# Two-layer graph network: degree-normalised aggregation, then four-head softmax attention over adjacency

A Trainium2 kernel in raw Bass, and a series of changes to it. Each change is traced through the code, then its result is given.

The kernel runs blocks of hand-written engine programs ordered by semaphores, over 26 row tiles taken as 13 pairs and over column blocks of 512 (six full, one of 256). The first layer multiplies a normalised feature matrix, split into high and low halves in `h16`, by a 0/1 adjacency mask, projects it and divides by the degree; a later block normalises again and forms attention scores. The last block walks segments of one column block and one head: ScalarE and VectorE build products in `t_ring`, split them into `hl_ring`, and TensorE accumulates them in `z_ps` and projects them into `o_ps`. Adjacency blocks are loaded into `e_blk`, reduced by a column maximum on GpSimd and exponentiated once per block on ScalarE. Credit memsets raise several semaphores in advance, so that a wait at `g + 1` lets a producer run a fixed number of ring slots ahead.

## The inputs

The reference program's inputs, by name, type and shape:

~~~text
x: float32 [3327, 512]
adj: float32 [3327, 3327]
L0_gnn_W: float32 [512, 512]
L0_gnn_b: float32 [512]
L1_gnn_W: float32 [512, 2048]
L1_gnn_a: float32 [4, 1024, 1]
~~~

## The kernel

This version passes the check below. Parts that the changes do not touch are left out, as marked.

~~~python
from contextlib import ExitStack
import concourse.bass as bass
from concourse import mybir
F32 = mybir.dt.float32
F16 = mybir.dt.float16
ALU = mybir.AluOpType
ACT = mybir.ActivationFunctionType
AX_X = mybir.AxisListType.X
RMAX = bass.bass_isa.ReduceOp.max
N = 3327
P = 128
NT = (N + P - 1) // P
NP = NT * P
LASTP = N - (NT - 1) * P
D = 512
KT = D // P
H = 4
PAIRS = NT // 2
BW = 512
NB = (NP + BW - 1) // BW
FULL = NP // BW
LASTW = NP - FULL * BW
IT = BW // P
EPS = 1e-5
SLOPE = 0.01
HS = 2.0 ** 11
PS = 2.0 ** 15
ZS = 2.0 ** -27
WS = 2.0 ** 15
COEF = 1.0 / (ZS * HS * WS * H)
TINY = 1e-30
LOWEST = -3.0e38
ADJ_RING = 4
A_RING = 2
T_RING = 3
HL_RING = 3
def width(b):
    return BW if not isinstance(b, int) or b < FULL else LASTW
def ring_loop(eng, total, ring, body):
    for slot in range(ring):
        body(slot, slot, 0)
    with eng.Fori(1, total // ring) as turn:
        for slot in range(ring):
            body(turn * ring + slot, slot, turn)
    for slot in range(total % ring):
        body(total // ring * ring + slot, slot, total // ring)
def slot_uses(total, ring, slot):
    return total // ring + (slot < total % ring)
def gnn_kernel(nc, x, adjT, W0, b0, W1, a1, out):
    x1_dram = nc.dram_tensor("x1_dram", (NP, D), F32, kind="Internal").ap()
    rows_dram = nc.dram_tensor("rows_dram", (2 * H + 1, NP), F32, kind="Internal").ap()
# ... lines 52 to 54 left out
    with ExitStack() as ctx:
        def sb(name, size, dt):
            return ctx.enter_context(nc.sbuf_tensor(name, [P, size], dt))
        def sem(name):
            return ctx.enter_context(nc.semaphore(name))
# ... lines 60 to 135 left out
        z_ps = ctx.enter_context(nc.psum_tensor("z_ps", [P, KT, 512], F32))
        o_ps = ctx.enter_context(nc.psum_tensor("o_ps", [P, 3, 512], F32))
        c_ps = ctx.enter_context(nc.psum_tensor("c_ps", [P, 512], F32))
# ... lines 139 to 147 left out
        def ln_scalars(dve, layer):
            nc.vector.tensor_scalar(ve[:], mv3[:, :, 1], EPS, None, ALU.add).then_inc(s_var, 1)
            dve.wait_ge(s_sqrt, layer + 1)
            link(dve, nc.vector.reciprocal(y0[:], sd[:]))
            link(dve, nc.vector.tensor_tensor(y1[:], y0[:], y0[:], ALU.mult))
            link(dve, nc.vector.tensor_tensor(y1[:], y1[:], ve[:], ALU.mult))
            link(dve, nc.vector.tensor_scalar(y1[:], y1[:], -0.5, 1.5, ALU.mult, ALU.add))
            link(dve, nc.vector.scalar_tensor_tensor(out=rs[:], in0=y1[:], scalar=HS, in1=y0[:],
                                                     op0=ALU.mult, op1=ALU.mult))
            nc.vector.scalar_tensor_tensor(out=nb[:], in0=mv3[:, :, 0], scalar=-1.0, in1=rs[:],
                                           op0=ALU.mult, op1=ALU.mult).then_inc(s_ln, 1)
        def ln_sqrt(act, layer):
            act.wait_ge(s_var, layer + 1)
# ... lines 161 to 177 left out
        with nc.Block() as block:
            @block.sync
            def _(sp):
                for c, (t0, t1) in enumerate(chunks):
                    sp.dma_start(xs[:, t0:t1, :], x_t[:, t0:t1, :]).then_inc(x_in[c], 16)
                sp.dma_start(a_bc, a1.rearrange("h (q c) o -> (h q) (c o)", q=2)
                             .partition_broadcast(P)).then_inc(a_in, 16)
                for k in range(KT):
                    sp.dma_start(w_raw[k], W1[k * P:(k + 1) * P, :]).then_inc(w_in[k], 16)
            @block.gpsimd
            def _(pool):
                nc.gpsimd.memset(ident[:], 0.0).then_inc(s_ident0, 1)
                nc.gpsimd.memset(valid[:], 1.0).then_inc(s_ident0, 1)
                pool.wait_ge(s_ident0, 2)
                nc.gpsimd.affine_select(out=ident[:], in_=ident[:], compare_op=ALU.not_equal, fill=1.0,
                                        base=0, pattern=[[-1, P]], channel_multiplier=1).then_inc(s_const, 1)
                nc.gpsimd.affine_select(out=valid[:, NT - 1:NT], in_=valid[:, NT - 1:NT],
                                        compare_op=ALU.is_ge, fill=0.0, base=LASTP - 1, pattern=[[0, 1]],
                                        channel_multiplier=-1).then_inc(s_const, 1)
                pool.wait_ge(s_wmx, 1)
                nc.gpsimd.partition_all_reduce(wmax[:], wmx1[:], P, RMAX).then_inc(s_wmax, 1)
            @block.scalar
            def _(act):
                ln_sqrt(act, 0)
                act.wait_ge(s_ln, 1)
                with act.Fori(0, PAIRS) as p:
                    act.wait_ge(stage_free, p + 1)
                    for u in range(2):
                        t = p * 2 + u
                        nc.scalar.activation(ln0_stage[:, p % 3, u], xs[:, t], ACT.Relu, bias=nb[:, bass.ds(t, 1)],
                                             scale=rs[:, bass.ds(t, 1)]).then_inc(stage_ready, 1)
                for k in range(KT):
                    act.wait_ge(w_scaled, k + 1)
                    nc.scalar.activation(w16[:, 0, k], w_raw[k], ACT.Copy).then_inc(w_hi, 1)
            @block.vector
            def _(dve):
# ... lines 214 to 224 left out
                with dve.Fori(0, PAIRS) as p:
                    dve.wait_ge(stage_ready, p * 2 + 2)
                    nc.vector.tensor_scalar(h16[:, 0, bass.ds(p * 2, 2)], ln0_stage[:, p % 3], 1.0, None,
                                            ALU.mult).then_inc(hi_done, 1)
                    dve.wait_ge(hi_done, p + 1)
                    nc.vector.tensor_tensor(h16[:, 1, bass.ds(p * 2, 2)], ln0_stage[:, p % 3],
                                            h16[:, 0, bass.ds(p * 2, 2)], ALU.subtract).then_inc(stage_free, 1)
                dve.wait_ge(s_const, 2)
                link(dve, nc.vector.tensor_scalar(invalid[:], valid[:, NT - 1:NT], -1.0, 1.0, ALU.mult, ALU.add))
# ... lines 234 to 251 left out
                for k in range(KT):
                    nc.vector.tensor_scalar(w_raw[k], w_raw[k], wsc[:], None, ALU.mult).then_inc(w_scaled, 1)
                for k in range(KT):
                    dve.wait_ge(w_hi, k + 1)
# ... lines 256 to 271 left out
        with nc.Block() as block:
            @block.sync
            def _(sp):
                def load(b, p, slot, turn):
                    W = width(b)
                    g = b * PAIRS + p
                    sp.wait_ge(mx_done, MX0 + 2 * (g - back(slot, turn)) + 2)
                    sp.dma_start(adj_ring[:, slot, :, 0:W],
                                 adj_t[:, bass.ds(p * 2, 2), bass.ds(b * BW, W)]).then_inc(adj_in[slot], 16)
                def back(slot, turn):
                    if isinstance(turn, int) and turn == 0:
                        return 1 if slot == 0 else ADJ_RING + 1
                    return ADJ_RING
                def block_loads(b):
                    for slot in range(ADJ_RING):
                        load(b, slot, slot, 0)
                    with sp.Fori(1, PAIRS // ADJ_RING) as turn:
                        for slot in range(ADJ_RING):
                            load(b, turn * ADJ_RING + slot, slot, turn)
                    load(b, PAIRS - 1, 0, PAIRS // ADJ_RING)
                sp.dma_start(w0_sb, W0.rearrange("(k p) n -> p k n", p=P)).then_inc(w0_in, 16)
                sp.dma_start(b0_bc, b0.partition_broadcast(P)).then_inc(b0_in, 16)
                with sp.Fori(0, FULL) as b:
                    block_loads(b)
                block_loads(FULL)
            @block.vector
            def _(dve):
                link(dve, nc.vector.memset(adj_cnt.bitcast(F32), 0.0))
                nc.vector.memset(adj_max, LOWEST).then_inc(mx_done, MX0)
                def pair(b, p, slot, turn):
                    W = width(b)
                    g = b * PAIRS + p
                    cols = bass.ds(b * BW, W)
                    dve.wait_ge(adj_in[slot], (b * slot_uses(PAIRS, ADJ_RING, slot) + turn + 1) * 16)
                    dve.wait_ge(a_pe, g + 1)
                    dve.wait_ge(a_act, g * 2 + 2)
                    for u in range(2):
                        nc.vector.tensor_scalar(a_ring[:, g % A_RING, u, 0:W], adj_ring[:, slot, u, 0:W], 0.0,
                                                valid[:, bass.ds(p * 2 + u, 1)], ALU.not_equal,
                                                ALU.mult).then_inc(a_ready, 1)
                    for u in range(2):
                        dve.wait_ge(mx_done, g * 2 + MX0 + u)
                        nc.vector.tensor_tensor(adj_max[:, cols], adj_max[:, cols], adj_ring[:, slot, u, 0:W],
                                                ALU.max).then_inc(mx_done, 1)
                        dve.wait_ge(a_ready, g * 2 + u + 1)
                        dve.wait_ge(cnt_done, g * 2 + u + 1)
                        nc.vector.tensor_tensor(adj_cnt[:, cols], adj_cnt[:, cols], a_ring[:, g % A_RING, u, 0:W],
                                                ALU.add).then_inc(cnt_done, 1)
# ... lines 320 to 328 left out
                def evacuate(b):
                    W = width(b)
# ... lines 331 to 344 left out
                nc.vector.memset(credits[:, 4:5], 0.0).then_inc(o0_out, 2)
                nc.vector.memset(credits[:, 5:6], 0.0).then_inc(o0_done, 1)
                dve.wait_ge(b0_in, 16)
                head(0)
# ... lines 349 to 358 left out
            def _(act):
                def block_work(b):
                    W = width(b)
                    Wv = W if W == BW else W - (NP - N)
                    with act.Fori(0, PAIRS) as p:
                        g = b * PAIRS + p
                        for u in range(2):
                            act.wait_ge(a_ready, g * 2 + u + 1)
                            act.wait_ge(a_act, g * 2 + u + 2 * A_RING - 1)
                            nc.scalar.activation(junk[:, u, 0:Wv], a_ring[:, g % A_RING, u, 0:Wv], ACT.Copy,
                                                 accum_out=degp3[:, bass.ds(p * 2 + u, 1), b]).then_inc(a_act, 1)
                    act.wait_ge(o0_done, b * IT + 1)
                    for k in range(KT):
                        if k < KT - 1:
                            act.wait_ge(s0_bank, b * (KT - 1) + k + 1)
                        else:
                            act.wait_ge(a_pe, (b + 1) * PAIRS + A_RING)
                        nc.scalar.activation(s0t[:, k, 0:W], z_ps[:, k, 0:W], ACT.Copy,
                                             scale=1.0 / HS).then_inc(s0_out, 1)
                with act.Fori(0, FULL) as b:
                    block_work(b)
                block_work(FULL)
            @block.tensor
            def _(pe):
                def pair(b, p, first=False, last=False, evacuated=None):
                    W = width(b)
                    g = b * PAIRS + p
                    pe.wait_ge(a_ready, g * 2 + 2)
                    for k in range(KT):
                        if evacuated is not None:
                            pe.wait_ge(s0_out, evacuated * KT + k + 1)
                        for u in range(2):
                            for s in range(2):
                                mm = nc.tensor.matmul(
                                    z_ps[:, k, 0:W], h16[:, s, p * 2 + u, k * P:(k + 1) * P],
                                    a_ring[:, g % A_RING, u, 0:W], start=first and u == 0 and s == 0,
                                    stop=last and u == 1 and s == 1)
                        if k == KT - 1:
                            mm.then_inc(a_pe, 1)
                        elif last:
                            mm.then_inc(s0_bank, 1)
                def project(b):
                    W = width(b)
                    n = W // P
                    pe.wait_ge(cnt_done, (b + 1) * NT + 1)
                    pe.wait_ge(cnt_sb, b + 1)
                    for it in range(n):
                        mm = nc.tensor.matmul(c_ps[:, it:it + 1], adj_cnt[:, bass.ds(b * BW + it * P, P)], ones16[:],
                                              start=True, stop=True)
                    mm.then_inc(cnt_ps, 1)
                    pe.wait_ge(s0_out, (b + 1) * KT)
                    for it in range(n):
                        f = b * IT + it
                        pe.wait_ge(o0_out, f + 1)
                        for k in range(KT):
                            mm = nc.tensor.matmul(o_ps[:, it % 2], s0t[:, k, it * P:(it + 1) * P], w0_sb[:, k],
                                                  start=k == 0, stop=k == KT - 1)
                        mm.then_inc(o0_done, 1)
                pe.wait_ge(w0_in, 16)
                pair(0, 0, first=True)
                with pe.Fori(0, FULL - 1) as b:
                    with pe.Fori(1, PAIRS - 1) as p:
                        pair(b, p)
                    pair(b, PAIRS - 1, last=True)
                    pair(b + 1, 0, first=True, evacuated=b)
                    project(b)
                for b in (FULL - 1, FULL):
                    with pe.Fori(1, PAIRS - 1) as p:
                        pair(b, p)
                    pair(b, PAIRS - 1, last=True)
                    if b < FULL:
                        pair(b + 1, 0, first=True, evacuated=b)
                    project(b)
# ... lines 432 to 454 left out
        NR = 2 * H + 1
        RH = NR * NT // 2
        max_groups = [(t, min(t + IT, NT)) for t in range(0, NT, IT)]
        row_stage = row_reg[:, 0:2 * P].rearrange("p (a i) -> p a i", a=2)
        with nc.Block() as block:
            @block.sync
            def _(sp):
                def load(p, slot, turn):
                    if not (isinstance(turn, int) and turn == 0):
                        sp.wait_ge(x1_ready, p * 2 - 4)
                    sp.dma_start(x_ring[:, slot], x_t[:, bass.ds(p * 2, 2), :]).then_inc(x_in1[slot], 16)
                def store(p):
                    sp.wait_ge(x1_ready, p * 2 + 2)
                    sp.dma_start(x1_t[:, bass.ds(p * 2, 2), :], xs[:, bass.ds(p * 2, 2)]).then_inc(x1_out, 16)
                for p in range(3):
                    load(p, p, 0)
                with sp.Fori(1, PAIRS // 3) as turn:
                    for slot in range(3):
                        load(turn * 3 + slot, slot, turn)
                        store(turn * 3 + slot - 3)
                load(PAIRS - 1, 0, PAIRS // 3)
                for p in range(PAIRS - 4, PAIRS):
                    store(p)
                sp.wait_ge(rt_sb, 2)
                rows_v = rows_dram.rearrange("r (t i) -> (r t) i", i=P)
                for a in range(2):
                    sp.dma_start(rows_v[a * RH:(a + 1) * RH, :], row_stage[0:RH, a]).then_inc(rows_out, 16)
                sp.wait_ge(rows_out, 32)
                sp.wait_ge(x1_out, 16 * PAIRS)
            @block.gpsimd
            def _(pool):
                pool.wait_ge(s_dmx, 1)
                nc.gpsimd.partition_all_reduce(dall[:], dmx[:], P, RMAX).then_inc(s_dall, 1)
            @block.scalar
            def _(act):
                ln_sqrt(act, 1)
                act.wait_ge(s_ln, 2)
                def relu(t, slot):
                    nc.scalar.activation(ln1_stage[:, slot, t % 2], xs[:, t], ACT.Relu, bias=nb[:, bass.ds(t, 1)],
                                         scale=rs[:, bass.ds(t, 1)]).then_inc(st1_ready, 1)
                for t in range(NT + 1):
                    if t < NT:
                        p = t // 2
                        if t % 2 == 0 and p >= 4:
                            act.wait_ge(st1_split, p - 3)
                            act.wait_ge(tr_ps, 2 * (p - 3))
                        relu(t, p % 4)
                    if t > 0:
                        act.wait_ge(tr_ps, t)
                        if t > 6:
                            act.wait_ge(sd_ps, t - 6)
                        nc.scalar.activation(ht_ring[:, (t - 1) % 6], o_ps[:, (t - 1) % 3]
                                             .rearrange("p (k i) -> p k i", k=KT), ACT.Copy).then_inc(tr_sb, 1)
                for h in range(H):
                    act.wait_ge(s_dn, h + 1)
                    for q, f in ((0, 1.0), (1, SLOPE)):
                        nc.scalar.activation(vv4[:, q, h], dn3[:, h], ACT.Exp, scale=f).then_inc(s_vv, 1)
                act.wait_ge(s_uarg, 2 * H)
                nc.scalar.activation(rows[:, 0:2 * H * NT], rows[:, 0:2 * H * NT], ACT.Exp).then_inc(s_uexp, 1)
                for a in range(2):
                    act.wait_ge(rt_ps, a + 1)
                    nc.scalar.activation(row_stage[0:RH, a], o_ps[0:RH, a, 0:P], ACT.Copy).then_inc(rt_sb, 1)
            @block.tensor
            def _(pe):
                for n, (t0, t1) in enumerate(max_groups):
                    if n >= KT:
                        pe.wait_ge(mt_red, n - KT + 1)
                    for t in range(t0, t1):
                        mm = nc.tensor.transpose(z_ps[:, n % KT, (t - t0) * P:(t - t0 + 1) * P],
                                                 adj_max[:, t * P:(t + 1) * P], ident[:])
                    mm.then_inc(mt_ps, 1)
                def scores(t):
                    pe.wait_ge(tr_sb, t + 1)
                    for k in range(KT):
                        mm = nc.tensor.matmul(c_ps[:, t * 2 * H:(t + 1) * 2 * H], ht_ring[:, t % 6, k], wa3[:, k],
                                              start=k == 0, stop=k == KT - 1)
                    mm.then_inc(sd_ps, 1)
                for t in range(NT):
                    pe.wait_ge(st1_ready, t + 1)
                    if t >= 3:
                        pe.wait_ge(tr_sb, t - 2)
                    for k in range(KT):
                        mm = nc.tensor.transpose(o_ps[:, t % 3, k * P:(k + 1) * P],
                                                 ln1_stage[:, (t // 2) % 4, t % 2, k * P:(k + 1) * P], ident[:])
                    mm.then_inc(tr_ps, 1)
                    if t >= 1:
                        scores(t - 1)
                scores(NT - 1)
                pe.wait_ge(s_rows, 1)
                pe.wait_ge(tr_sb, NT)
                for a in range(2):
                    nc.tensor.transpose(o_ps[0:RH, a, 0:P], rows[:, a * RH:(a + 1) * RH],
                                        ident[:]).then_inc(rt_ps, 1)
            @block.vector
            def _(dve):
                link(dve, nc.vector.tensor_reduce(deg[:], degp3, AX_X, ALU.add))
                link(dve, nc.vector.tensor_tensor(deg[:, NT - 1:NT], deg[:, NT - 1:NT], invalid[:], ALU.add))
                link(dve, nc.vector.reciprocal(rdeg[:], deg[:]))
                def x1_pair(p, slot, turn):
                    dve.wait_ge(x_in1[slot], (turn + 1) * 16)
                    for u in range(2):
                        t = p * 2 + u
                        nc.vector.scalar_tensor_tensor(out=xs[:, t], in0=xs[:, t], scalar=rdeg[:, bass.ds(t, 1)],
                                                       in1=x_ring[:, slot, u], op0=ALU.mult,
                                                       op1=ALU.add).then_inc(x1_ready, 1)
                    for u in range(2):
                        t = p * 2 + u
                        dve.wait_ge(x1_ready, t + 1)
                        nc.vector.bn_stats(bst3[:, t], xs[:, t]).then_inc(x1_bst, 1)
                ring_loop(dve, PAIRS, 3, x1_pair)
                dve.wait_ge(x1_bst, NT)
                for t in range(NT):
                    nc.vector.bn_aggr(mv3[:, t], bst3[:, t]).then_inc(s_mv1, 1)
                dve.wait_ge(s_mv1, NT)
                ln_scalars(dve, 1)
                for n, (t0, t1) in enumerate(max_groups):
                    dve.wait_ge(mt_ps, n + 1)
                    nc.vector.tensor_reduce(rows3[:, 2 * H, t0:t1],
                                            z_ps[:, n % KT, 0:(t1 - t0) * P].rearrange("p (t i) -> p t i", i=P),
                                            AX_X, ALU.max).then_inc(mt_red, 1)
                with dve.Fori(0, PAIRS) as p:
                    dve.wait_ge(st1_ready, p * 2 + 2)
                    nc.vector.tensor_scalar(h16[:, 0, bass.ds(p * 2, 2)], ln1_stage[:, p % 4], 1.0, None,
                                            ALU.mult).then_inc(hi1_done, 1)
                    dve.wait_ge(hi1_done, p + 1)
                    nc.vector.tensor_tensor(h16[:, 1, bass.ds(p * 2, 2)], ln1_stage[:, p % 4],
                                            h16[:, 0, bass.ds(p * 2, 2)], ALU.subtract).then_inc(st1_split, 1)
                dve.wait_ge(sd_ps, NT)
                link(dve, nc.vector.tensor_scalar(sdc, c_ps[:, 0:NT * 2 * H], 1.0 / HS, None, ALU.mult))
                nc.vector.tensor_reduce(dmx[:], sdc.rearrange("p (t r) -> p r t", r=2 * H), AX_X,
                                        ALU.max).then_inc(s_dmx, 1)
                dve.wait_ge(s_dall, 1)
                for h in range(H):
                    nc.vector.tensor_scalar(dn3[:, h], sdc3[:, :, 2 * h + 1], dall[:, 2 * h + 1:2 * h + 2], None,
                                            ALU.subtract).then_inc(s_dn, 1)
                for h in range(H):
                    link(dve, nc.vector.tensor_scalar(qq[:], sdc3[:, :, 2 * h], dall[:, 2 * h + 1:2 * h + 2], None,
                                                      ALU.add))
                    link(dve, nc.vector.scalar_tensor_tensor(out=lk[:], in0=qq[:], scalar=SLOPE, in1=qq[:],
                                                             op0=ALU.mult, op1=ALU.max))
                    nc.vector.tensor_tensor(rows3[:, 2 * h], qq[:], lk[:], ALU.subtract).then_inc(s_uarg, 1)
                    nc.vector.scalar_tensor_tensor(out=rows3[:, 2 * h + 1], in0=qq[:], scalar=SLOPE, in1=lk[:],
                                                   op0=ALU.mult, op1=ALU.subtract).then_inc(s_uarg, 1)
                    dve.wait_ge(s_uarg, 2 * h + 2)
                dve.wait_ge(s_vv, 2 * H)
                link(dve, nc.vector.tensor_scalar(vv[:].rearrange("p (r t) -> p r t", t=NT)[:, :, NT - 1],
                                                  vv[:].rearrange("p (r t) -> p r t", t=NT)[:, :, NT - 1],
                                                  valid[:, NT - 1:NT], None, ALU.mult))
                dve.wait_ge(s_uexp, 1)
                nc.vector.tensor_scalar(rows[:, 0:2 * H * NT], rows[:, 0:2 * H * NT], PS, None,
                                        ALU.mult).then_inc(s_rows, 1)
        u_in = [sem(f"u_in{h}") for h in range(H)]
        e_in = [sem(f"e_in{p}") for p in range(PAIRS)]
        mb_in = sem("mb_in")
        x1_in = sem("x1_in")
        out_st = sem("out_st")
        e_sub = sem("e_sub")
        e_ready = sem("e_ready")
        t1_ready = sem("t1_ready")
# ... lines 614 to 627 left out
        SEG_E = 4
        def seg_next(b, h):
            return (b, h + 1) if h < H - 1 else ((b + 1, 0) if not isinstance(b, int) or b < FULL else None)
        def o_before(b, h):
            if isinstance(b, int) and b == FULL:
                return FULL * H * IT + h * (LASTW // P)
            return (b * H + h) * IT
        def blocks(eng, body):
            with eng.Fori(0, FULL - 1) as b:
                body(b)
            body(FULL - 1)
            body(FULL)
        with nc.Block() as block:
            @block.sync
            def _(sp):
                def load_u(b, h):
                    W = width(b)
                    sp.dma_start(u_bc[:, h, :, 0:W], rows_dram[2 * h:2 * h + 2, bass.ds(b * BW, W)]
                                 .partition_broadcast(P)).then_inc(u_in[h], 16)
                def load_max(b):
                    W = width(b)
                    sp.dma_start(max_bc[:, 0:W], rows_dram[2 * H, bass.ds(b * BW, W)]
                                 .partition_broadcast(P)).then_inc(mb_in, 16)
                def load_e(b, p):
                    W = width(b)
                    sp.dma_start(e_blk[:, bass.ds(p * 2, 2), 0:W],
                                 adj_t[:, bass.ds(p * 2, 2), bass.ds(b * BW, W)]).then_inc(e_in[p], 16)
                def load_x1(b):
                    n = width(b) // P
                    sp.dma_start(out_acc[:, 0:n], x1_t[:, bass.ds(b * IT, n), :]).then_inc(x1_in, 16)
                def store(b):
                    sp.wait_ge(o_out, (b + 1) * H * IT + 2 if not isinstance(b, int) or b < FULL
                               else FULL * H * IT + H * LASTW // P + 2)
                    if isinstance(b, int) and b == FULL:
                        r0 = FULL * BW
                        sp.dma_start(out[r0:r0 + P, :], out_acc[:, 0]).then_inc(out_st, 16)
                        sp.dma_start(out[r0 + P:N, :], out_acc[0:LASTP, 1]).then_inc(out_st, 16)
                    else:
                        sp.dma_start(out[bass.ds(b * BW, BW), :].rearrange("(t p) d -> p t d", p=P),
                                     out_acc[:, 0:IT]).then_inc(out_st, 16)
                load_max(0)
                load_u(0, 0)
                for p in range(PAIRS):
                    load_e(0, p)
                for h in range(1, H):
                    load_u(0, h)
                load_x1(0)
                def body(b):
                    if not isinstance(b, int) or b < FULL:
                        nxt = b + 1
                        for h in range(H - 1):
                            sp.wait_ge(p_ready, (b * H + h + 1) * PAIRS)
                            load_u(nxt, h)
                        sp.wait_ge(e_sub, (b + 1) * NT)
                        load_max(nxt)
                        for p in range(PAIRS):
                            sp.wait_ge(p_ready, (b * H + H - 1) * PAIRS + p + 1)
                            load_e(nxt, p)
                        sp.wait_ge(p_ready, (b + 1) * H * PAIRS)
                        load_u(nxt, H - 1)
                    store(b)
                    if not isinstance(b, int) or b < FULL:
                        sp.wait_ge(out_st, (b + 1) * 16)
                        load_x1(nxt)
                    else:
                        sp.wait_ge(out_st, (FULL + 2) * 16)
                blocks(sp, body)
            @block.gpsimd
            def _(pool):
                def body(b):
                    W = width(b)
                    for p in range(PAIRS):
                        pool.wait_ge(e_in[p], (b + 1) * 16)
                        pool.wait_ge(mb_in, (b + 1) * 16)
                        for u in range(2):
                            t = p * 2 + u
                            nc.gpsimd.tensor_tensor(e_blk[:, t, 0:W], e_blk[:, t, 0:W], max_bc[:, 0:W],
                                                    ALU.subtract).then_inc(e_sub, 1)
                blocks(pool, body)
            @block.scalar
            def _(act):
                def exp_e(b, p):
                    W = width(b)
                    act.wait_ge(e_sub, b * NT + p * 2 + 2)
                    e = e_blk[:, bass.ds(p * 2, 2), 0:W]
                    nc.scalar.activation(e, e, ACT.Exp).then_inc(e_ready, 1)
                def pair(b, h, p, e=None):
                    W = width(b)
                    g = (b * H + h) * PAIRS + p
                    act.wait_ge(lo_ready, g + 1)
                    for u in range(2):
                        nc.scalar.activation(t_ring[:, g % T_RING, u, 0:W], u_bc[:, h, 0, 0:W], ACT.Copy,
                                             scale=vv4[:, 0, h, bass.ds(p * 2 + u, 1)]).then_inc(t1_ready, 1)
                    if e is not None:
                        exp_e(*e)
                    act.wait_ge(hl_free, g + 1)
                    act.wait_ge(p_ready, g + 1)
                    nc.scalar.activation(hl_ring[:, g % HL_RING, 0, :, 0:W], t_ring[:, g % T_RING, :, 0:W],
                                         ACT.Copy).then_inc(hi_ready, 1)
                def evacuate(b, h):
                    W = width(b)
                    q = b * H + h
                    act.wait_ge(o_done, o_before(b, h) + 1)
                    for k in range(KT):
                        if k < KT - 1:
                            act.wait_ge(z_bank, q * (KT - 1) + k + 1)
                        else:
                            act.wait_ge(hl_free, (q + 1) * PAIRS + HL_RING)
                        nc.scalar.activation(z16[:, 0, k, 0:W], z_ps[:, k, 0:W], ACT.Copy,
                                             scale=ZS).then_inc(z_hi, 1)
                def first_pair(b, h):
                    act.wait_ge(u_in[h], (b + 1) * 16)
                    pair(b, h, 0, early_e(b, h, 0))
                def early_e(b, h, p):
                    if h > 0:
                        return None
                    return (b, p) if isinstance(b, int) and b == 0 else (b, p + PAIRS - SEG_E)
                def segment(b, h):
                    if h == 0:
                        for p in range(1, SEG_E):
                            pair(b, h, p, early_e(b, h, p))
                        with act.Fori(SEG_E, PAIRS) as p:
                            pair(b, h, p, early_e(b, h, p) if isinstance(b, int) and b == 0 else None)
                    elif h == H - 1 and (not isinstance(b, int) or b < FULL):
                        for p in range(1, SEG_E):
                            pair(b, h, p)
                        with act.Fori(SEG_E, PAIRS) as p:
                            pair(b, h, p, (b + 1, p - SEG_E))
                    else:
                        with act.Fori(1, PAIRS) as p:
                            pair(b, h, p)
                    nxt = seg_next(b, h)
                    if nxt:
                        first_pair(*nxt)
                    evacuate(b, h)
                first_pair(0, 0)
                for h in range(H):
                    segment(0, h)
                with act.Fori(1, FULL - 1) as b:
                    for h in range(H):
                        segment(b, h)
                for b in (FULL - 1, FULL):
                    for h in range(H):
                        segment(b, h)
            @block.vector
            def _(dve):
                nc.vector.memset(credits[:, 6:7], 0.0).then_inc(lo_ready, T_RING)
                nc.vector.memset(credits[:, 7:8], 0.0).then_inc(hl_free, HL_RING)
                nc.vector.memset(credits[:, 8:9], 0.0).then_inc(rs_ps, 2)
                nc.vector.memset(credits[:, 9:10], 0.0).then_inc(rs_sb, 1)
                nc.vector.memset(credits[:, 10:11], 0.0).then_inc(o_done, 1)
                nc.vector.memset(credits[:, 11:12], 0.0).then_inc(o_out, 2)
                def pair(b, h, p):
                    W = width(b)
                    q = b * H + h
                    g = q * PAIRS + p
                    tp = t_ring[:, g % T_RING, :, 0:W]
                    for u in range(2):
                        dve.wait_ge(t1_ready, g * 2 + u + 1)
                        tu = t_ring[:, g % T_RING, u, 0:W]
                        nc.vector.scalar_tensor_tensor(out=tu, in0=u_bc[:, h, 1, 0:W],
                                                       scalar=vv4[:, 1, h, bass.ds(p * 2 + u, 1)], in1=tu,
                                                       op0=ALU.mult, op1=ALU.max).then_inc(stt_done, 1)
                    dve.wait_ge(stt_done, g * 2 + 2)
                    if h == 0:
                        dve.wait_ge(e_ready, b * PAIRS + p + 1)
                    nc.vector.tensor_tensor(tp, tp, e_blk[:, bass.ds(p * 2, 2), 0:W], ALU.mult).then_inc(p_ready, 1)
                    dve.wait_ge(p_ready, g + 1)
                    acc = p_acc[:, h % 2, :, 0:W]
                    if isinstance(p, int) and p == 0:
                        dve.wait_ge(rs_ps, q + 1)
                        nc.vector.tensor_scalar(acc, tp, 1.0, None, ALU.mult).then_inc(acc_done, 1)
                    else:
                        dve.wait_ge(acc_done, g)
                        nc.vector.tensor_tensor(acc, acc, tp, ALU.add).then_inc(acc_done, 1)
                    dve.wait_ge(hi_ready, g + 1)
                    nc.vector.tensor_tensor(hl_ring[:, g % HL_RING, 1, :, 0:W], tp,
                                            hl_ring[:, g % HL_RING, 0, :, 0:W], ALU.subtract).then_inc(lo_ready, 1)
                def evacuate_z(b, h):
                    W = width(b)
# ... lines 808 to 813 left out
                def add_out(b, h):
                    W = width(b)
                    q = b * H + h
                    n = W // P
                    dve.wait_ge(rs_ps, q + 3)
                    nc.vector.reciprocal(rinv[:, 0:n], c_ps[:, 0:n]).then_inc(rinv_done, 1)
                    dve.wait_ge(rinv_done, q + 1)
                    nc.vector.tensor_scalar(rcoef[:, 0:n], rinv[:, 0:n], coef0[:], None,
                                            ALU.mult).then_inc(rs_sb, 1)
                    dve.wait_ge(rs_sb, q + 2)
                    if h == 0:
                        dve.wait_ge(x1_in, (b + 1) * 16)
                    for it in range(n):
                        f = o_before(b, h) + it
                        dve.wait_ge(o_done, f + 2)
                        if h > 0:
                            dve.wait_ge(o_out, f - n + 3)
                        nc.vector.scalar_tensor_tensor(out=out_acc[:, it], in0=o_ps[:, it % 3],
                                                       scalar=rcoef[:, it:it + 1], in1=out_acc[:, it],
                                                       op0=ALU.mult, op1=ALU.add).then_inc(o_out, 1)
                def segment(b, h):
                    with dve.Fori(3, PAIRS) as p:
                        pair(b, h, p)
                    nxt = seg_next(b, h)
                    if nxt:
                        pair(*nxt, 0)
                    evacuate_z(b, h)
                    if nxt:
                        pair(*nxt, 1)
                        pair(*nxt, 2)
                    add_out(b, h)
                for p in range(3):
                    pair(0, 0, p)
                def body(b):
                    for h in range(H):
                        segment(b, h)
                blocks(dve, body)
            @block.tensor
            def _(pe):
                def pair(b, h, p, first=False, last=False, before=None):
                    W = width(b)
                    g = (b * H + h) * PAIRS + p
                    r = g % HL_RING
                    pe.wait_ge(lo_ready, g + 1 + T_RING)
                    for k in range(KT):
                        if before is not None:
                            pe.wait_ge(z_lo, before * KT + k + 1)
                        for u in range(2):
                            hk = [h16[:, s, p * 2 + u, k * P:(k + 1) * P] for s in range(2)]
                            for n, (hs, ps) in enumerate(((0, 0), (0, 1), (1, 0))):
                                mm = nc.tensor.matmul(z_ps[:, k, 0:W], hk[hs], hl_ring[:, r, ps, u, 0:W],
                                                      start=first and u == 0 and n == 0,
                                                      stop=last and u == 1 and n == 2)
                        if k == KT - 1:
                            mm.then_inc(hl_free, 1)
                        elif last:
                            mm.then_inc(z_bank, 1)
                def project(b, h):
                    W = width(b)
                    n = W // P
                    q = b * H + h
                    pe.wait_ge(acc_done, (q + 1) * PAIRS)
                    pe.wait_ge(rs_sb, q + 1)
                    for it in range(n):
                        for u in range(2):
                            mm = nc.tensor.matmul(c_ps[:, it:it + 1], p_acc[:, h % 2, u, it * P:(it + 1) * P],
                                                  ones32[:], start=u == 0, stop=u == 1)
                    mm.then_inc(rs_ps, 1)
                    pe.wait_ge(z_lo, (q + 1) * KT)
                    for it in range(n):
                        pe.wait_ge(o_out, o_before(b, h) + 2 + (it >= 3))
                        for k in range(KT):
                            for m, (zs, ws) in enumerate(((0, 0), (0, 1), (1, 0))):
                                mm = nc.tensor.matmul(o_ps[:, it % 3], z16[:, zs, k, it * P:(it + 1) * P],
                                                      w16[:, ws, k, h * D:(h + 1) * D], start=k == 0 and m == 0,
                                                      stop=k == KT - 1 and m == 2)
                        mm.then_inc(o_done, 1)
                def segment(b, h):
                    with pe.Fori(1, PAIRS - 1) as p:
                        pair(b, h, p)
                    pair(b, h, PAIRS - 1, last=True)
                    nxt = seg_next(b, h)
                    if nxt:
                        pair(*nxt, 0, first=True, before=b * H + h)
                    project(b, h)
                pair(0, 0, 0, first=True)
                def body(b):
                    for h in range(H):
                        segment(b, h)
                blocks(pe, body)
def kernel(x, adj, L0_gnn_W, L0_gnn_b, L1_gnn_W, L1_gnn_a):
# ... lines 905 to 920 left out
    args = [nc.dram_tensor(name, a.shape, mybir.dt.from_np(a.dtype), kind="ExternalInput").ap()
            for name, a in arrays.items()]
    out = nc.dram_tensor("out_dram", (N, D), F32, kind="ExternalOutput").ap()
# ... lines 924 to 927 left out
~~~

## The check

Each version is built for the chip and then run in the instruction-level simulator with its race detector on. The run must end, and the outputs must be finite and agree with the reference within bounds. A version can fail by a data race (a PSUM bank conflict among them), a semaphore race, a deadlock, NaN or inf, wrong values, a read of memory that it has not written, or a refusal by the build. The simulator fills memory that was never written with NaN and refuses most reads of bytes that still belong to an earlier tile.

## Change 1, to the kernel above

This one passes the check and is taken as given; a later change starts from it.

~~~diff
--- before.py
+++ after.py
@@ -711,15 +711,13 @@
                     act.wait_ge(e_sub, b * NT + p * 2 + 2)
                     e = e_blk[:, bass.ds(p * 2, 2), 0:W]
                     nc.scalar.activation(e, e, ACT.Exp).then_inc(e_ready, 1)
-                def pair(b, h, p, e=None):
+                def pair(b, h, p):
                     W = width(b)
                     g = (b * H + h) * PAIRS + p
                     act.wait_ge(lo_ready, g + 1)
                     for u in range(2):
                         nc.scalar.activation(t_ring[:, g % T_RING, u, 0:W], u_bc[:, h, 0, 0:W], ACT.Copy,
                                              scale=vv4[:, 0, h, bass.ds(p * 2 + u, 1)]).then_inc(t1_ready, 1)
-                    if e is not None:
-                        exp_e(*e)
                     act.wait_ge(hl_free, g + 1)
                     act.wait_ge(p_ready, g + 1)
                     nc.scalar.activation(hl_ring[:, g % HL_RING, 0, :, 0:W], t_ring[:, g % T_RING, :, 0:W],
@@ -735,32 +733,38 @@
                             act.wait_ge(hl_free, (q + 1) * PAIRS + HL_RING)
                         nc.scalar.activation(z16[:, 0, k, 0:W], z_ps[:, k, 0:W], ACT.Copy,
                                              scale=ZS).then_inc(z_hi, 1)
-                def first_pair(b, h):
+                def head_start(b, h):
                     act.wait_ge(u_in[h], (b + 1) * 16)
-                    pair(b, h, 0, early_e(b, h, 0))
-                def early_e(b, h, p):
-                    if h > 0:
-                        return None
-                    return (b, p) if isinstance(b, int) and b == 0 else (b, p + PAIRS - SEG_E)
+                    for p in range(2):
+                        if h == 0 and not (isinstance(b, int) and b == 0):
+                            exp_e(b, p + PAIRS - SEG_E)
+                        pair(b, h, p)
                 def segment(b, h):
                     if h == 0:
-                        for p in range(1, SEG_E):
-                            pair(b, h, p, early_e(b, h, p))
+                        for p in range(2, SEG_E):
+                            if isinstance(b, int) and b == 0:
+                                pair(b, h, p)
+                            else:
+                                exp_e(b, p + PAIRS - SEG_E)
+                                pair(b, h, p)
                         with act.Fori(SEG_E, PAIRS) as p:
-                            pair(b, h, p, early_e(b, h, p) if isinstance(b, int) and b == 0 else None)
+                            pair(b, h, p)
                     elif h == H - 1 and (not isinstance(b, int) or b < FULL):
-                        for p in range(1, SEG_E):
+                        for p in range(2, SEG_E):
                             pair(b, h, p)
                         with act.Fori(SEG_E, PAIRS) as p:
-                            pair(b, h, p, (b + 1, p - SEG_E))
+                            pair(b, h, p)
+                            exp_e(b + 1, p - SEG_E)
                     else:
-                        with act.Fori(1, PAIRS) as p:
+                        with act.Fori(2, PAIRS) as p:
                             pair(b, h, p)
                     nxt = seg_next(b, h)
                     if nxt:
-                        first_pair(*nxt)
+                        head_start(*nxt)
                     evacuate(b, h)
-                first_pair(0, 0)
+                with act.Fori(0, PAIRS) as p:
+                    exp_e(0, p)
+                head_start(0, 0)
                 for h in range(H):
                     segment(0, h)
                 with act.Fori(1, FULL - 1) as b:
@@ -828,7 +832,7 @@
                         dve.wait_ge(o_done, f + 2)
                         if h > 0:
                             dve.wait_ge(o_out, f - n + 3)
-                        nc.vector.scalar_tensor_tensor(out=out_acc[:, it], in0=o_ps[:, it % 3],
+                        nc.vector.scalar_tensor_tensor(out=out_acc[:, it], in0=o_ps[:, it % 2],
                                                        scalar=rcoef[:, it:it + 1], in1=out_acc[:, it],
                                                        op0=ALU.mult, op1=ALU.add).then_inc(o_out, 1)
                 def segment(b, h):
@@ -837,9 +841,9 @@
                     nxt = seg_next(b, h)
                     if nxt:
                         pair(*nxt, 0)
+                        pair(*nxt, 1)
                     evacuate_z(b, h)
                     if nxt:
-                        pair(*nxt, 1)
                         pair(*nxt, 2)
                     add_out(b, h)
                 for p in range(3):
@@ -881,10 +885,11 @@
                     mm.then_inc(rs_ps, 1)
                     pe.wait_ge(z_lo, (q + 1) * KT)
                     for it in range(n):
-                        pe.wait_ge(o_out, o_before(b, h) + 2 + (it >= 3))
+                        f = o_before(b, h) + it
+                        pe.wait_ge(o_out, f + 1)
                         for k in range(KT):
                             for m, (zs, ws) in enumerate(((0, 0), (0, 1), (1, 0))):
-                                mm = nc.tensor.matmul(o_ps[:, it % 3], z16[:, zs, k, it * P:(it + 1) * P],
+                                mm = nc.tensor.matmul(o_ps[:, it % 2], z16[:, zs, k, it * P:(it + 1) * P],
                                                       w16[:, ws, k, h * D:(h + 1) * D], start=k == 0 and m == 0,
                                                       stop=k == KT - 1 and m == 2)
                         mm.then_inc(o_done, 1)
~~~

## Change 2, on top of change 1

~~~diff
--- before.py
+++ after.py
@@ -563,7 +563,7 @@
                         nc.vector.bn_stats(bst3[:, t], xs[:, t]).then_inc(x1_bst, 1)
                 ring_loop(dve, PAIRS, 3, x1_pair)
                 dve.wait_ge(x1_bst, NT)
-                for t in range(NT):
+                with dve.Fori(0, NT) as t:
                     nc.vector.bn_aggr(mv3[:, t], bst3[:, t]).then_inc(s_mv1, 1)
                 dve.wait_ge(s_mv1, NT)
                 ln_scalars(dve, 1)
@@ -574,8 +574,7 @@
                                             AX_X, ALU.max).then_inc(mt_red, 1)
                 with dve.Fori(0, PAIRS) as p:
                     dve.wait_ge(st1_ready, p * 2 + 2)
-                    nc.vector.tensor_scalar(h16[:, 0, bass.ds(p * 2, 2)], ln1_stage[:, p % 4], 1.0, None,
-                                            ALU.mult).then_inc(hi1_done, 1)
+                    nc.vector.tensor_copy(h16[:, 0, bass.ds(p * 2, 2)], ln1_stage[:, p % 4]).then_inc(hi1_done, 1)
                     dve.wait_ge(hi1_done, p + 1)
                     nc.vector.tensor_tensor(h16[:, 1, bass.ds(p * 2, 2)], ln1_stage[:, p % 4],
                                             h16[:, 0, bass.ds(p * 2, 2)], ALU.subtract).then_inc(st1_split, 1)
@@ -604,7 +603,7 @@
                 nc.vector.tensor_scalar(rows[:, 0:2 * H * NT], rows[:, 0:2 * H * NT], PS, None,
                                         ALU.mult).then_inc(s_rows, 1)
         u_in = [sem(f"u_in{h}") for h in range(H)]
-        e_in = [sem(f"e_in{p}") for p in range(PAIRS)]
+        e_in = [sem(f"e_in{s}") for s in range(ADJ_RING)]
         mb_in = sem("mb_in")
         x1_in = sem("x1_in")
         out_st = sem("out_st")
@@ -648,10 +647,10 @@
                     W = width(b)
                     sp.dma_start(max_bc[:, 0:W], rows_dram[2 * H, bass.ds(b * BW, W)]
                                  .partition_broadcast(P)).then_inc(mb_in, 16)
-                def load_e(b, p):
+                def load_e(b, p, slot):
                     W = width(b)
                     sp.dma_start(e_blk[:, bass.ds(p * 2, 2), 0:W],
-                                 adj_t[:, bass.ds(p * 2, 2), bass.ds(b * BW, W)]).then_inc(e_in[p], 16)
+                                 adj_t[:, bass.ds(p * 2, 2), bass.ds(b * BW, W)]).then_inc(e_in[slot], 16)
                 def load_x1(b):
                     n = width(b) // P
                     sp.dma_start(out_acc[:, 0:n], x1_t[:, bass.ds(b * IT, n), :]).then_inc(x1_in, 16)
@@ -668,7 +667,9 @@
                 load_max(0)
                 load_u(0, 0)
                 for p in range(PAIRS):
-                    load_e(0, p)
+                    if p >= ADJ_RING:
+                        sp.wait_ge(e_sub, (p - ADJ_RING + 1) * 2)
+                    load_e(0, p, p % ADJ_RING)
                 for h in range(1, H):
                     load_u(0, h)
                 load_x1(0)
@@ -680,9 +681,12 @@
                             load_u(nxt, h)
                         sp.wait_ge(e_sub, (b + 1) * NT)
                         load_max(nxt)
-                        for p in range(PAIRS):
+                        def refill(p, slot, turn):
+                            if not (isinstance(turn, int) and turn == 0):
+                                sp.wait_ge(e_sub, (b + 1) * NT + (p - ADJ_RING + 1) * 2)
                             sp.wait_ge(p_ready, (b * H + H - 1) * PAIRS + p + 1)
-                            load_e(nxt, p)
+                            load_e(nxt, p, slot)
+                        ring_loop(sp, PAIRS, ADJ_RING, refill)
                         sp.wait_ge(p_ready, (b + 1) * H * PAIRS)
                         load_u(nxt, H - 1)
                     store(b)
@@ -696,13 +700,14 @@
             def _(pool):
                 def body(b):
                     W = width(b)
-                    for p in range(PAIRS):
-                        pool.wait_ge(e_in[p], (b + 1) * 16)
+                    def pair(p, slot, turn):
+                        pool.wait_ge(e_in[slot], (b * slot_uses(PAIRS, ADJ_RING, slot) + turn + 1) * 16)
                         pool.wait_ge(mb_in, (b + 1) * 16)
                         for u in range(2):
                             t = p * 2 + u
                             nc.gpsimd.tensor_tensor(e_blk[:, t, 0:W], e_blk[:, t, 0:W], max_bc[:, 0:W],
                                                     ALU.subtract).then_inc(e_sub, 1)
+                    ring_loop(pool, PAIRS, ADJ_RING, pair)
                 blocks(pool, body)
             @block.scalar
             def _(act):
~~~

This change replaces the per-pair `e_in` semaphores with `ADJ_RING` shared ones, adds `e_sub` waits before reloads, and rewrites two VectorE steps. Two things are to be checked: whether each `e_in[slot]` count GpSimd awaits can be reached only once that pair's own load has landed, and whether the `e_sub` waits in `refill` and the initial loads can be met without later DMAs from the same queue.

Thirteen loads per block share four semaphores: `slot_uses` gives slot 0 four and slots 1 to 3 three. GpSimd waits for `(b * slot_uses(PAIRS, ADJ_RING, slot) + turn + 1) * 16`, the ordinal of that pair's own load on its slot. From `p = 4` an initial load first waits for `e_sub` at `(p - ADJ_RING + 1) * 2`, the subtractions of pair `p - 4`. `refill` does likewise on turns 1 to 3, and turn 0 follows `sp.wait_ge(e_sub, (b + 1) * NT)`. Those subtractions stand behind GpSimd's wait on the slot, so at most one load is in flight per semaphore. The Trainium skill's page "DMA: Bandwidth & Descriptors" asks for just that; the count then means the pair's own data.

Subtracting pair `p - 4` needs that pair's load and `mb_in`. `load_max(0)`, or `load_max(nxt)`, and the load of `p - 4` are all issued earlier on SP's queue, so no `e_sub` wait needs a later DMA.

On VectorE, `bn_aggr` still makes 26 increments in its `Fori`, and `tensor_copy` stores what multiplying by 1.0 stored.

Verdict: it passes the check.

Result: the version passed the check.

## Change 3, on top of change 2

~~~diff
--- before.py
+++ after.py
@@ -37,9 +37,7 @@
 def width(b):
     return BW if not isinstance(b, int) or b < FULL else LASTW
 def ring_loop(eng, total, ring, body):
-    for slot in range(ring):
-        body(slot, slot, 0)
-    with eng.Fori(1, total // ring) as turn:
+    with eng.Fori(0, total // ring) as turn:
         for slot in range(ring):
             body(turn * ring + slot, slot, turn)
     for slot in range(total % ring):
@@ -563,7 +561,7 @@
                         nc.vector.bn_stats(bst3[:, t], xs[:, t]).then_inc(x1_bst, 1)
                 ring_loop(dve, PAIRS, 3, x1_pair)
                 dve.wait_ge(x1_bst, NT)
-                with dve.Fori(0, NT) as t:
+                for t in range(NT):
                     nc.vector.bn_aggr(mv3[:, t], bst3[:, t]).then_inc(s_mv1, 1)
                 dve.wait_ge(s_mv1, NT)
                 ln_scalars(dve, 1)
@@ -574,7 +572,8 @@
                                             AX_X, ALU.max).then_inc(mt_red, 1)
                 with dve.Fori(0, PAIRS) as p:
                     dve.wait_ge(st1_ready, p * 2 + 2)
-                    nc.vector.tensor_copy(h16[:, 0, bass.ds(p * 2, 2)], ln1_stage[:, p % 4]).then_inc(hi1_done, 1)
+                    nc.vector.tensor_scalar(h16[:, 0, bass.ds(p * 2, 2)], ln1_stage[:, p % 4], 1.0, None,
+                                            ALU.mult).then_inc(hi1_done, 1)
                     dve.wait_ge(hi1_done, p + 1)
                     nc.vector.tensor_tensor(h16[:, 1, bass.ds(p * 2, 2)], ln1_stage[:, p % 4],
                                             h16[:, 0, bass.ds(p * 2, 2)], ALU.subtract).then_inc(st1_split, 1)
~~~

This change folds the first turn of `ring_loop` into its `Fori`, and returns `bn_aggr` to an unrolled loop and the `h16` copy to `tensor_scalar`. Two things are to be checked: whether the `e_sub` wait that `refill` now also issues on turn 0 can be met there, and whether the `e_in[slot]` and `x_in1[slot]` thresholds are right with a register `turn` starting at 0.

On turn 0 `turn` is now a register, so `isinstance(turn, int)` is false and `refill` issues `sp.wait_ge(e_sub, (b + 1) * NT + (p - ADJ_RING + 1) * 2)`. For `p` 0 to 3 the added term is -6, -4, -2 and 0. The thresholds are at most `(b + 1) * 26`, and SP has just passed `sp.wait_ge(e_sub, (b + 1) * NT)`, so all four are met on arrival; the lowest, at `b = 0`, is 20. Turns 1 and 2 and the tail, `p = 12` with integer turn 3, wait for pair `p - 4` of the next block, whose load and `load_max(nxt)` are already issued.

GpSimd's `(b * slot_uses(...) + turn + 1) * 16` at turn 0 is one load past the earlier blocks' total. Slot 0 runs turns 0 to 2 and tail turn 3, four uses; the others run three.

For `x1_pair` the ring is 3: turns 0 to 3, then pair 12 on slot 0 with turn 4. SP's loads give slot 0 five increments, 80, and slots 1 and 2 four, 64, matching `(turn + 1) * 16`. The two restored VectorE forms compute the same values with the same increments.

Verdict: it passes the check.

Result: the version passed the check.

## Change 4, to the kernel above

~~~diff
--- before.py
+++ after.py
@@ -696,13 +696,14 @@
             def _(pool):
                 def body(b):
                     W = width(b)
-                    for p in range(PAIRS):
-                        pool.wait_ge(e_in[p], (b + 1) * 16)
+                    def pair(p, slot, turn):
+                        pool.wait_ge(e_in[slot], (b * slot_uses(PAIRS, ADJ_RING, slot) + turn + 1) * 16)
                         pool.wait_ge(mb_in, (b + 1) * 16)
                         for u in range(2):
                             t = p * 2 + u
                             nc.gpsimd.tensor_tensor(e_blk[:, t, 0:W], e_blk[:, t, 0:W], max_bc[:, 0:W],
                                                     ALU.subtract).then_inc(e_sub, 1)
+                    ring_loop(pool, PAIRS, ADJ_RING, pair)
                 blocks(pool, body)
             @block.scalar
             def _(act):
~~~

This change makes GpSimd walk the pairs through `ring_loop`, waiting on `e_in[slot]` with counts built from `slot_uses`, while `load_e` stays as it was. Two things are to be checked: whether the increments `load_e` makes let each `e_in[slot]` reach the count GpSimd awaits, and whether that wait covers the `e_blk` pair the subtraction then reads.

`load_e(b, p)` still ends in `.then_inc(e_in[p], 16)`, so each of the 13 semaphores gets one increment of 16 per block. GpSimd waits on `e_in[slot]` for slots 0 to 3 only. In block 0 turn 0 asks for 16, which the loads of pairs 0 to 3 give, and `e_sub` reaches 8. Pair 4 is slot 0, turn 1: it asks `e_in[0]` for `(0 + 1 + 1) * 16 = 32`, while block 0 supplies 16. The next increment is `load_e(1, 0)`.

That load sits on SP behind `sp.wait_ge(p_ready, (b * H + h + 1) * PAIRS)`, 13 for `h = 0`. VectorE has made 4 products; for pair 4 it waits for `e_ready` at 5. ScalarE gives that in `exp_e(0, 4)`, which waits for `e_sub` at 10, and GpSimd has stopped at 8. GpSimd waits for SP, SP for VectorE, VectorE for ScalarE, ScalarE for GpSimd.

Pair 4's own load raises `e_in[4]`, which GpSimd no longer reads. The closed circle decides, since GpSimd parks before subtracting pair 4.

Verdict: it deadlocks.

Result: the version deadlocked.

~~~text
DeadlockException: Deadlock detected!
simulate(): machine quiescent with 5 timeline(s) still parked — deadlock:
  Core 0: ACT waits for PL, PL waits for SP, SP waits for DVE, DVE waits for ACT.
  The program has branches, so an instruction said to be still to come may never run.
  Core 0: ACT is stuck at I-11761 (FusedRegOps, just before kernel.py:714): e_sub (Sem187) is 8 and must be >= 10. PL I-3843 (TensorTensor, kernel.py:704) adds 1 on each pass of its loop, and PL is stuck in that loop at I-3875; 53 more instructions would add to it.
  Core 0: PL is stuck at I-3875 (EventSemaphore, just before kernel.py:704): e_in0 (Sem171) is 16 and must be >= 32. SP I-3651 (DMACopy, kernel.py:653) would add 16, but comes 12 instructions after I-11701, where SP is stuck; 1 more instruction would add to it.
[cut]
~~~

## Change 5, on top of change 2

~~~diff
--- before.py
+++ after.py
@@ -563,7 +563,7 @@
                         nc.vector.bn_stats(bst3[:, t], xs[:, t]).then_inc(x1_bst, 1)
                 ring_loop(dve, PAIRS, 3, x1_pair)
                 dve.wait_ge(x1_bst, NT)
-                with dve.Fori(0, NT) as t:
+                for t in range(NT):
                     nc.vector.bn_aggr(mv3[:, t], bst3[:, t]).then_inc(s_mv1, 1)
                 dve.wait_ge(s_mv1, NT)
                 ln_scalars(dve, 1)
@@ -574,7 +574,8 @@
                                             AX_X, ALU.max).then_inc(mt_red, 1)
                 with dve.Fori(0, PAIRS) as p:
                     dve.wait_ge(st1_ready, p * 2 + 2)
-                    nc.vector.tensor_copy(h16[:, 0, bass.ds(p * 2, 2)], ln1_stage[:, p % 4]).then_inc(hi1_done, 1)
+                    nc.vector.tensor_scalar(h16[:, 0, bass.ds(p * 2, 2)], ln1_stage[:, p % 4], 1.0, None,
+                                            ALU.mult).then_inc(hi1_done, 1)
                     dve.wait_ge(hi1_done, p + 1)
                     nc.vector.tensor_tensor(h16[:, 1, bass.ds(p * 2, 2)], ln1_stage[:, p % 4],
                                             h16[:, 0, bass.ds(p * 2, 2)], ALU.subtract).then_inc(st1_split, 1)
@@ -700,9 +701,9 @@
             def _(pool):
                 def body(b):
                     W = width(b)
+                    pool.wait_ge(mb_in, (b + 1) * 16)
                     def pair(p, slot, turn):
                         pool.wait_ge(e_in[slot], (b * slot_uses(PAIRS, ADJ_RING, slot) + turn + 1) * 16)
-                        pool.wait_ge(mb_in, (b + 1) * 16)
                         for u in range(2):
                             t = p * 2 + u
                             nc.gpsimd.tensor_tensor(e_blk[:, t, 0:W], e_blk[:, t, 0:W], max_bc[:, 0:W],
@@ -780,12 +781,12 @@
                         segment(b, h)
             @block.vector
             def _(dve):
-                nc.vector.memset(credits[:, 6:7], 0.0).then_inc(lo_ready, T_RING)
-                nc.vector.memset(credits[:, 7:8], 0.0).then_inc(hl_free, HL_RING)
-                nc.vector.memset(credits[:, 8:9], 0.0).then_inc(rs_ps, 2)
-                nc.vector.memset(credits[:, 9:10], 0.0).then_inc(rs_sb, 1)
-                nc.vector.memset(credits[:, 10:11], 0.0).then_inc(o_done, 1)
-                nc.vector.memset(credits[:, 11:12], 0.0).then_inc(o_out, 2)
+                nc.vector.memset(qq[:], 0.0).then_inc(lo_ready, T_RING)
+                nc.vector.memset(qq[:], 0.0).then_inc(hl_free, HL_RING)
+                nc.vector.memset(qq[:], 0.0).then_inc(rs_ps, 2)
+                nc.vector.memset(qq[:], 0.0).then_inc(rs_sb, 1)
+                nc.vector.memset(qq[:], 0.0).then_inc(o_done, 1)
+                nc.vector.memset(qq[:], 0.0).then_inc(o_out, 2)
                 def pair(b, h, p):
                     W = width(b)
                     q = b * H + h
@@ -805,7 +806,7 @@
                     acc = p_acc[:, h % 2, :, 0:W]
                     if isinstance(p, int) and p == 0:
                         dve.wait_ge(rs_ps, q + 1)
-                        nc.vector.tensor_scalar(acc, tp, 1.0, None, ALU.mult).then_inc(acc_done, 1)
+                        nc.vector.tensor_copy(acc, tp).then_inc(acc_done, 1)
                     else:
                         dve.wait_ge(acc_done, g)
                         nc.vector.tensor_tensor(acc, acc, tp, ALU.add).then_inc(acc_done, 1)
~~~

This change hoists the `mb_in` wait to once per block, points the six credit memsets at `qq`, and uses `tensor_copy` to start `p_acc` and again `tensor_scalar` for `h16`. Two things are to be checked: whether `qq` may be overwritten six times there without waits or a remaining reader, and whether one `mb_in` wait covers every `max_bc` read of its block.

In the preceding block the last readers of `qq` for each head are the two steps that write `rows3`, and `dve.wait_ge(s_uarg, 2 * h + 2)` follows them, at 8 for the last head. So the first `nc.vector.memset(qq[:], 0.0)` has no outstanding reader there. Next, however, five more memsets write the same `qq[:]`, and no VectorE wait stands between any two. The first raises `lo_ready`, the second `hl_free`, and VectorE waits for neither in between. The old targets, `credits[:, 6:7]` to `credits[:, 11:12]`, were six disjoint columns and needed no order.

The hoisted wait asks `mb_in` for `(b + 1) * 16` before the block's first subtraction, and GpSimd's later instructions are issued behind it. `load_max(nxt)` is issued only after `e_sub` reaches `(b + 1) * NT`, all 26 subtractions, so `max_bc` stays whole for the block.

The break is therefore at the second memset, which writes `qq` with no wait on the first: an unordered write after write for the race detector. A chip would not be harmed, since all six store the same 0.0.

Verdict: it fails with a data race.

Result: the version failed with a data race.

~~~text
RaceCondition: Single-core race (core 0)
WRITE(qq) without proper synchronization with prior op WRITE(qq) which is DVE instruction #902, but this WRITE is only synchronized with DVE instructions through #901.
Prior Instruction I-6071 : DVE Memset out=[dt.float32@qq_set:[[26, 128], [1, 26]]] mode=Const constant=0  update:S[lo_ready]+=3
Current Instruction I-6072 : DVE Memset out=[dt.float32@qq_set:[[26, 128], [1, 26]]] mode=Const constant=0  update:S[hl_free]+=3
~~~
